# A change to a kernel

A Trainium2 kernel in raw Bass. Each change is traced through the code before it is run; then its result is given, and at the end why.

## The inputs

From the reference program:

~~~python
kernel_name = 'mk_conv_preact_d4_conv_nchw64_r2_d1e8b8'
~~~

The reference program's inputs, by name, type and shape:

~~~text
x: float32 [32, 32, 32, 32]
L0_conv_Wg: float32 [32, 8]
L0_conv_bg: float32 [8]
L0_conv_Wexp: float32 [8, 32, 32, 3, 3]
L0_conv_bexp: float32 [8, 32]
L1_conv_w_route: float32 [4, 32]
L1_conv_b_route: float32 [4]
L1_conv_w_experts: float32 [4, 32, 32, 3, 3]
L2_conv_codebook: float32 [512, 32]
L3_conv_w_grid: float32 [18, 32]
L3_conv_b_grid: float32 [18]
L3_conv_w_conv: float32 [32, 32, 3, 3]
~~~

## The kernel

This version passes the check below. Parts that the changes do not touch are left out, as marked.

~~~python
from contextlib import ExitStack
import numpy as np
import concourse.bass as bass
from concourse import mybir
ALU = mybir.AluOpType
ACT = mybir.ActivationFunctionType
AX = mybir.AxisListType
F32 = mybir.dt.float32
U32 = mybir.dt.uint32
BF16 = mybir.dt.bfloat16
F16 = mybir.dt.float16
B, C, H, W = 32, 32, 32, 32
PIX = H * W
IMG = 4
GROUPS = B // IMG
P = IMG * C
PS = 8
NV = H // PS + 1
PATCHES = NV * NV
WIN = PS + 2
G0 = NV * PS + 2
WROW = WIN * WIN
CUT = PS * WIN
E0 = 8
HALF = 4
ROWN = NV * PS * PS
E1 = 4
G1 = W + 2
TAPS = 9
DENSE = 3
GT = TAPS - DENSE
BLK = 4
NBLK = W // BLK
XB = 4
KC = NBLK // XB
XW = BLK + 1
UNIT = 4
ZR = NBLK * DENSE
CODES = 512
CCH = CODES // 128
TILES = PIX // 128
CORN = 4
CHUNKS = -(-(W + 1) * G1 // 128)
TROWS = CHUNKS * 128
XP3 = TROWS + G1 + 2
ROW = GT * CORN * C
TC = TAPS * C
EPS = 1e-5
RING = 8
GROUP_TILES = 32
WHOLE = float(3 << 22)
FAR = 100.0
PARTS = 3
INPUTS = ["x", "Wg", "bg", "Wexp", "bexp", "w_route", "b_route", "w_mix", "codebook", "codebook_t",
          "w_grid", "b_grid", "w_conv", "ident", "pick_expert", "sum_experts", "same_image",
          "code_iota", "first_rank", "grid", "row_at", "column_at", "block_at"]
def build(nc, A):
    ctx = ExitStack()
    with ctx:
        def sb(name, shape, dt=F32):
            return ctx.enter_context(nc.sbuf_tensor(name, shape, dt))
        def bank(name):
            return ctx.enter_context(nc.psum_tensor(name, [128, 512], F32))
        def sem(name):
            return ctx.enter_context(nc.semaphore(name))
        ident = sb("ident_sb", [128, 128])
        pick = sb("pick_sb", [IMG * E0, 2 * IMG, 128])
        sume = sb("sume_sb", [128, C])
        same = sb("same_sb", [128, 128])
        iota = sb("iota_sb", [128, CODES], F16)
        rank = sb("rank_sb", [PATCHES, IMG, E0])
        grid = sb("grid_sb", [128, 2, TILES * TAPS])
        w0 = sb("w0", [3 * C, 3, 2, 128])
        bexp = sb("bexp_sb", [128, 2])
        wg = sb("wg_sb", [128, IMG * E0])
        bg = sb("bg_sb", [PATCHES, IMG, E0])
        wmix = sb("wmix", [128, E1, TC])
        wroute = sb("wroute", [128, E1])
        broute = sb("broute", [128, E1])
        cb2 = sb("cb2", [128, CODES])
        negone = sb("negone", [C, 1])
        codes = sb("codes", [128, CCH * C])
        codes_b = sb("codes_b", [128, PARTS, CCH * C], BF16)
        wgrid = sb("wgrid", [128, IMG * 2 * TAPS])
        bgrid = sb("bgrid", [128, 2 * TAPS])
        wc = sb("wc", [128, 3, C])
        row_at = sb("row_at_sb", [128, 1])
        column_at = sb("column_at_sb", [128, XW])
        block_at = sb("block_at_sb", [128, NBLK])
        xres = sb("xres", [128, PIX])
        xfin = sb("xfin", [128, 2, PIX])
        stats = sb("stats", [128, 2, 6])
        mv = sb("mv", [128, 2])
        ve = sb("ve", [128, 1])
        sd = sb("sd", [128, 1])
        nr = sb("nr", [128, 4])
        xp0 = sb("xp0", [128, G0 * G0])
        arena = sb("arena", [128, IMG * PATCHES * CUT])
        xs0 = arena[0:3 * C, :].rearrange("p (i n s) -> p i n s", i=IMG, s=CUT)
        cells = arena[:, 0:IMG * TROWS].rearrange("p (i n q c) -> p i n q c", i=IMG, q=CORN, c=C)
        z = arena[:, IMG * TROWS:IMG * TROWS + TILES * IMG * ZR].rearrange("p (t i b d) -> p t i b d", t=TILES, i=IMG, b=NBLK)
        zrow = arena[0:IMG * ZR, IMG * TROWS + TILES * IMG * ZR:IMG * TROWS + TILES * IMG * ZR + PIX]
        cbsq = xfin[0:C, 1, 0:CODES]
        iota_f = xfin[:, 0, 0:CODES]
        codes_rest = xfin[:, 0, CODES:CODES + CCH * C]
        qx = arena[:, 0:PIX].rearrange("p (t c) -> p t c", c=128)
        wsum = sb("wsum", [128, PATCHES])
        feat = sb("feat", [PATCHES, 128])
        feat_t = sb("feat_t", [128, PATCHES])
        rowsum = sb("rowsum", [128, G0, NV])
        lg = sb("lg", [PATCHES, 6, IMG, E0])
        mx = sb("mx", [PATCHES, 3, IMG])
        rt_t = sb("rt_t", [IMG * E0, PATCHES])
        rtb = sb("rtb", [128, 2 * IMG, PATCHES])
        ex0 = sb("ex0", [128, IMG, 2, ROWN])
        blocks = sb("blocks", [128, 2 * NV * ROWN])
        win = blocks[:, 0:PATCHES * WROW].rearrange("p (n s) -> p n s", s=WROW)
        yc = blocks[:, 0:NV * ROWN]
        yb = blocks[:, NV * ROWN:2 * NV * ROWN]
        xp1 = sb("xp1", [128, G1 * G1])
        sm1 = sb("sm1", [128, 4, E1])
        mix = sb("mix", [128, TC])
        bd1 = sb("bd1", [128, TAPS, 128])
        xn2 = sb("xn2", [128, PIX])
        xs2 = sb("xs2", [128, IMG, 128])
        onehot = sb("onehot", [128, 2, CODES], BF16)
        onehot_t = sb("onehot_t", [128, 2, CODES], BF16)
        ident_b = sb("ident_b", [128, 128], BF16)
        top = sb("top", [128, 2, 8])
        code = sb("code", [128, 2, 8], U32)
        q2 = sb("q2", [128, PIX])
        xp3 = sb("xp3", [128, XP3])
        pos = sb("pos", [128, 2, IMG, TILES * TAPS])
        cell = sb("cell", [128, 2, IMG, TILES * TAPS])
        over = sb("over", [128, 2, IMG, TILES * TAPS])
        idx = sb("idx_sb", [128, 2, IMG, TILES, TAPS], U32)
        wq = sb("wq", [128, 2, IMG, TILES, GT * CORN])
        blk = sb("blk", [128, 2, IMG, TILES, DENSE])
        near = sb("near", [128, 2, IMG, TILES, DENSE, XW])
        tent = sb("tent", [128, 2, KC, DENSE, 128 * UNIT])
        picture = sb("picture", [128, 2, KC, XW * C])
        strip = sb("strip", [128, DENSE, XW, C])
        ring = sb("ring", [128, RING, ROW])
        pair = sb("pair", [128, GT, 2, C])
        samp = sb("samp", [128, 2, TC])
        samp_t = sb("samp_t", [128, 3, 128])
        fin = sb("fin", [128, PIX])
        P0, P1, P2, P3, P4, P5, PT, PO = [bank(f"bank{n}") for n in range(8)]
        PP = [P0, P1, P2, P3, P4]
        SCORES = [P0, P1, P3]
        CELLS = [P2, P3, P4]
        win_dram = nc.dram_tensor("windows", [IMG, C * PATCHES, WROW], F32).ap()
        sum_dram = nc.dram_tensor("window_means", [IMG, C * PATCHES], F32).ap()
        y_dram = nc.dram_tensor("y_patches", [IMG, C * PATCHES, PS * PS], F32).ap()
        table = [[nc.dram_tensor(f"cells_{h}_{i}", [TROWS, CORN * C], F32).ap() for i in range(IMG)] for h in range(2)]
        flat_dram = [[nc.dram_tensor(f"flat_{h}_{i}", [TROWS, C], F32).ap() for i in range(IMG)] for h in range(2)]
        z_dram = [[nc.dram_tensor(f"z_rows_{h}_{i}", [TILES // UNIT, ZR, 128 * UNIT], F32).ap() for i in range(IMG)]
                  for h in range(2)]
        loaded = sem("loaded")
        loaded_later = sem("loaded_later")
        zeroed = sem("zeroed")
        sq_ready = sem("sq_ready")
        norms_ready = sem("norms_ready")
        x_loaded = sem("x_loaded")
        x3_ready = sem("x3_ready")
        var_ready = sem("var_ready")
        sd_ready = sem("sd_ready")
        win_ready = sem("win_ready")
        win_out = [sem(f"win_out{i}") for i in range(IMG)]
        xs0_loaded = sem("xs0_loaded")
        wsum_ready = sem("wsum_ready")
        wsum_out = sem("wsum_out")
        feat_loaded = sem("feat_loaded")
        feat_turned = sem("feat_turned")
        feat_sb = sem("feat_sb")
        logit_ready = sem("logit_ready")
        diff_ready = sem("diff_ready")
        exp_ready = sem("exp_ready")
        route_ready = sem("route_ready")
        route_t = sem("route_t")
        route_t_sb = sem("route_t_sb")
        route_b = sem("route_b")
        conv0_done = sem("conv0_done")
        relu_done = sem("relu_done")
        gated = sem("gated")
        sum0_done = sem("sum0_done")
        yc_done = sem("yc_done")
        y_out = [sem(f"y_out{i}") for i in range(IMG)]
        y_in = sem("y_in")
        pooled = sem("pooled")
        rlog_ready = sem("rlog_ready")
        z_ready = sem("z_ready")
        ez_ready = sem("ez_ready")
        bd_ready = sem("bd_ready")
        conv1_done = sem("conv1_done")
        x2_ready = sem("x2_ready")
        xn2_ready = sem("xn2_ready")
        staged2 = sem("staged2")
        score_done = sem("score_done")
        onehot_ready = sem("onehot_ready")
        turned = sem("turned")
        turned_sb = sem("turned_sb")
        q_done = sem("q_done")
        qx_ready = sem("qx_ready")
        qx_turned = sem("qx_turned")
        xn3_ready = sem("xn3_ready")
        flat3_ready = sem("flat3_ready")
        off_done = sem("off_done")
        cells_t = sem("cells_t")
        cells_sb = sem("cells_sb")
        tabled = [sem(f"tabled{i}") for i in range(IMG)]
        idx_ready = sem("idx_ready")
        flat_out = [sem(f"flat_out{i}") for i in range(IMG)]
        rows_ready = sem("rows_ready")
        rows_turned = sem("rows_turned")
        rows_sb = sem("rows_sb")
        rows_out = [sem(f"rows_out{i}") for i in range(IMG)]
        tent_loaded = [sem(f"tent_loaded{u}") for u in range(2)]
        picture_loaded = [sem(f"picture_loaded{u}") for u in range(2)]
        tent_ready = sem("tent_ready")
        strip_done = sem("strip_done")
        consumed = sem("consumed")
        gathered = [sem(f"gathered{t}") for t in range(RING)]
        samp_ready = sem("samp_ready")
        samp_turned = sem("samp_turned")
        samp_sb = sem("samp_sb")
        conv3_done = sem("conv3_done")
        result_sb = sem("result_sb")
        fin_ready = sem("fin_ready")
        stored = [sem(f"stored{i}") for i in range(IMG)]
        block = ctx.enter_context(nc.Block())
        SLOTS = {"windows": (0, 1), "route": (1, 3), "conv1": (10, 13), "scores": (13, 14), "norm3": (16, 18),
                 "rest": (18, GROUP_TILES)}
        ROW_SLOTS = {0: {1: 3}, 1: {1: 4}, 2: {1: 5}, 3: {0: 6, 2: 7}, 4: {1: 8}}
        Y_SLOT = 9
        SCORE_SLOTS = {2: 14, 5: 15}
        @block.sync
        def _(sp):
            for dst, src in (
                (ident[:], A["ident"]), (pick[:], A["pick_expert"]), (sume[:], A["sum_experts"]),
                (same[:], A["same_image"]), (rank[:], A["first_rank"]), (grid[:], A["grid"]),
                (w0[:], A["Wexp"]), (bexp[:], A["bexp"]), (bg[:], A["bg"].partition_broadcast(PATCHES)),
                (row_at[:], A["row_at"]), (column_at[:], A["column_at"].partition_broadcast(128)),
                (block_at[:], A["block_at"].partition_broadcast(128)),
            ):
                sp.dma_start(dst, src).then_inc(loaded, 16)
            sp.wait_ge(zeroed, 1)
            for i in range(IMG):
                r = slice(C * i, C * (i + 1))
                sp.dma_start(wg[r, E0 * i:E0 * (i + 1)], A["Wg"]).then_inc(loaded, 16)
            for i in range(IMG):
                r = slice(C * i, C * (i + 1))
                sp.dma_start(wgrid[r, 2 * TAPS * i:2 * TAPS * (i + 1)], A["w_grid"]).then_inc(loaded, 16)
            def store(b, i):
                if b < 0:
                    return
                sp.wait_ge(fin_ready, IMG * b + i + 1)
                sp.dma_start(A["out"][P * b + C * i:P * b + C * (i + 1), :],
                             fin[C * i:C * (i + 1), :]).then_inc(stored[i], 16)
            def front(g):
                sp.wait_ge(wsum_ready, g + 1)
                sp.dma_start(sum_dram.rearrange("i (c n) -> (i c) n", c=C), wsum[:]).then_inc(wsum_out, 16)
                sp.wait_ge(wsum_out, 16 * (g + 1))
                sp.dma_start(feat[:].rearrange("n (i c) -> n i c", i=IMG),
                             sum_dram.rearrange("i (n c) -> n i c", c=C)).then_inc(feat_loaded, 16)
                sp.wait_ge(win_ready, g + 1)
                if g > 0:
                    sp.wait_ge(xs0_loaded, 16 * 3 * IMG * g)
                for i in range(IMG):
                    sp.dma_start(win_dram[i].rearrange("(c n) s -> c (n s)", c=C),
                                 win[C * i:C * (i + 1)].rearrange("p n s -> p (n s)")).then_inc(win_out[i], 16)
                if g > 0:
                    for i in range(IMG):
                        sp.wait_ge(tabled[i], 16 * g)
                        sp.wait_ge(flat_out[i], 16 * g)
                        sp.wait_ge(rows_out[i], 16 * g)
                for i in range(IMG):
                    sp.wait_ge(win_out[i], 16 * (g + 1))
                    for dy in range(3):
                        sp.dma_start(xs0[C * dy:C * (dy + 1), i, :, :],
                                     win_dram[i].rearrange("(p c) s -> c p s", c=C)[:, :, dy * WIN:dy * WIN + CUT]
                                     ).then_inc(xs0_loaded, 16)
                most = (NV - 1) * NV
                full = most * C // PATCHES
                for part, (rows, n0, n1, c0, c1) in enumerate(
                        ((NV - 1, 0, most, 0, full), (NV, most, PATCHES, full, C))):
                    sp.wait_ge(yc_done, NV * g + rows)
                    if part == 0 and g > 0:
                        sp.wait_ge(y_in, 16 * 2 * IMG * g)
                    for i in range(IMG):
                        sp.dma_start(y_dram[i].rearrange("(p c) s -> c p s", c=C)[:, n0:n1],
                                     yc[C * i:C * (i + 1), PS * PS * n0:PS * PS * n1].rearrange(
                                         "c (p s) -> c p s", s=PS * PS)).then_inc(y_out[i], 16)
                    for i in range(IMG):
                        sp.wait_ge(y_out[i], 16 * (2 * g + part + 1))
                        sp.dma_start(yb[C * i + c0:C * i + c1, :],
                                     y_dram[i].rearrange("(c n) s -> c (n s)", c=C)[c0:c1]).then_inc(y_in, 16)
                sp.wait_ge(cells_sb, CHUNKS * (g + 1))
                for i in range(IMG):
                    sp.dma_start(table[g % 2][i].rearrange("(n p) c -> p n c", p=128),
                                 cells[:, i].rearrange("p n q c -> p n (q c)")).then_inc(tabled[i], 16)
                for i in range(IMG):
                    sp.dma_start(flat_dram[g % 2][i].rearrange("(n p) c -> p n c", p=128),
                                 cells[:, i, :, 0, :]).then_inc(flat_out[i], 16)
                sp.wait_ge(rows_sb, 2 * (g + 1))
                for i in range(IMG):
                    sp.dma_start(z_dram[g % 2][i].rearrange("h r n -> r h n"),
                                 zrow[ZR * i:ZR * (i + 1), :].rearrange("r (h n) -> r h n", h=TILES // UNIT)
                                 ).then_inc(rows_out[i], 16)
                for i in range(IMG):
                    store(g - 1, i)
            for g in range(GROUPS):
                front(g)
            for i in range(IMG):
                store(GROUPS - 1, i)
            for i in range(IMG):
                sp.wait_ge(stored[i], 16 * GROUPS)
        @block.gpsimd
        def _(pool):
            for i in range(IMG):
                r = slice(C * i, C * (i + 1))
                pool.dma_start(wmix[r], A["w_mix"]).then_inc(loaded_later, 16)
                pool.dma_start(wroute[r], A["w_route"]).then_inc(loaded_later, 16)
            pool.dma_start(broute[:], A["b_route"].partition_broadcast(128)).then_inc(loaded_later, 16)
            pool.dma_start(cb2[0:C, :], A["codebook_t"]).then_inc(loaded_later, 16)
            pool.dma_start(codes[:].rearrange("p (k c) -> p k c", c=C),
                           A["codebook"].rearrange("(k p) c -> p k c", p=128)).then_inc(loaded_later, 16)
            pool.dma_start(iota_f, A["code_iota"]).then_inc(loaded_later, 16)
            pool.dma_start(bgrid[:], A["b_grid"].partition_broadcast(128)).then_inc(loaded_later, 16)
            for r in range(3):
                n = min(128, TC - 128 * r)
                pool.dma_start(wc[0:n, r, :], A["w_conv"][128 * r:128 * r + n, :]).then_inc(loaded_later, 16)
            for g in range(GROUPS):
                for n in range(GROUP_TILES):
                    i, t = divmod(n, TILES)
                    if t == 0:
                        pool.wait_ge(idx_ready, 2 * g + min(i, 1) + 1)
                        pool.wait_ge(tabled[i], 16 * (g + 1))
                    full = GROUP_TILES * g + n - RING + 1
                    if full > 0:
                        pool.wait_ge(consumed, full)
                    for k in range(GT):
                        pool.indirect_dma_start(
                            ring[:, n % RING, CORN * C * k:CORN * C * (k + 1)], None, table[g % 2][i],
                            bass.IndirectOffsetOnAxis(ap=idx[:, g % 2, i, t, k:k + 1], axis=0),
                        ).then_inc(gathered[n % RING], 16)
        @block.scalar
        def _(act):
            def load_x(g):
                if g == GROUPS:
                    return
                if g > 0:
                    act.wait_ge(x3_ready, g)
                act.dma_start(xres[:], A["x"][P * g:P * (g + 1), :]).then_inc(x_loaded, 16)
            def root(g, n):
                act.wait_ge(var_ready, 4 * g + n + 1)
                act.activation(sd[:], ve[:], ACT.Sqrt).then_inc(sd_ready, 1)
            def copy_result(b, n):
                N = GROUP_TILES * b + n
                i, t = divmod(n, TILES)
                r = slice(C * i, C * (i + 1))
                if t == 0 and b > 0:
                    act.wait_ge(stored[i], 16 * b)
                act.wait_ge(conv3_done, N + 1)
                act.copy(fin[r, 128 * t:128 * (t + 1)], PO[r, 0:128]).then_inc(result_sb, 1)
            def copy_samples(b, n):
                N = GROUP_TILES * b + n
                act.wait_ge(samp_turned, N + 1)
                if N > 0:
                    act.wait_ge(conv3_done, N)
                act.copy(samp_t[:, 0:2, :], PT[:, 0:256].rearrange("p (r n) -> p r n", r=2)).then_inc(samp_sb, 1)
                act.copy(samp_t[0:C, 2, :], PT[0:C, 256:384]).then_inc(samp_sb, 1)
            def load_tent(U):
                u = U % 2
                b, r = divmod(U, GROUP_TILES // UNIT)
                if b >= GROUPS:
                    return
                i, h = divmod(r, TILES // UNIT)
                if r < 2:
                    for j in range(IMG):
                        act.wait_ge(rows_out[j], 16 * (b + 1))
                if U >= 2:
                    act.wait_ge(strip_done, UNIT * (U - 1))
                src = z_dram[b % 2][i][h]
                src = bass.AP(src.tensor, src.offset, [[128 * UNIT * ZR // XB, XB], [0, H],
                                                       [1, 128 * UNIT * ZR // XB]])
                act.dma_start(tent[:, u].rearrange("p c d n -> p (c d n)"), src).then_inc(tent_loaded[u], 16)
            def load_picture(J):
                b, i = divmod(J, IMG)
                if b >= GROUPS:
                    return
                if i < 2:
                    for j in range(IMG):
                        act.wait_ge(flat_out[j], 16 * (b + 1))
                if J >= 2:
                    act.wait_ge(strip_done, TILES * (J - 1))
                src = flat_dram[b % 2][i]
                for q in range(XB):
                    at = src.offset + C * (G1 + 1 + BLK * q)
                    act.dma_start(picture[H * q:H * (q + 1), J % 2],
                                  bass.AP(src.tensor, at, [[G1 * C, H], [XB * BLK * C, KC], [1, XW * C]])
                                  ).then_inc(picture_loaded[J % 2], 16)
            def make_tent(U):
                if U >= GROUPS * GROUP_TILES // UNIT:
                    return
                act.wait_ge(tent_loaded[U % 2], 16 * (U // 2 + 1))
                for c in range(KC):
                    w = tent[:, U % 2, c].rearrange("p d n -> p (d n)")
                    act.activation(w, w, ACT.Abs, bias=row_at[:, 0:1])
                act.drain()
                for c in range(KC):
                    w = tent[:, U % 2, c].rearrange("p d n -> p (d n)")
                    act.activation(w, w, ACT.Relu, bias=1.0, scale=-1.0).then_inc(tent_ready, 1)
            def tiles(b, first, end):
                if b < 0:
                    return
                for n in range(first, end):
                    N = GROUP_TILES * b + n
                    if n > 0:
                        copy_result(b, n - 1)
                    if N % UNIT == UNIT - 1:
                        load_tent((N + 1) // UNIT + 1)
                    if N % TILES == TILES - 1:
                        load_picture((N + 1) // TILES + 1)
                    copy_samples(b, n)
                    if N % UNIT == 1:
                        make_tent(N // UNIT + 1)
                if end == GROUP_TILES:
                    copy_result(b, end - 1)
            def front(g):
                b = g - 1
                root(g, 0)
                tiles(b, *SLOTS["windows"])
                act.wait_ge(diff_ready, g + 1)
                act.activation(lg[:, 2], lg[:, 1], ACT.Exp).then_inc(exp_ready, 1)
                tiles(b, *SLOTS["route"])
                def relu(v, i):
                    n = IMG * (NV * g + v) + i
                    for h in range(2):
                        act.wait_ge(conv0_done, 2 * n + h + 1)
                        act.activation(ex0[:, i, h, :], PP[2 * (i % 2) + h][:, 0:ROWN], ACT.Relu,
                                       bias=bexp[:, h:h + 1]).then_inc(relu_done, 1)
                def sums(v):
                    act.wait_ge(sum0_done, NV * g + v + 1)
                    if v == 0:
                        for i in range(IMG):
                            act.wait_ge(win_out[i], 16 * (g + 1))
                    act.copy(yc[:, v * ROWN:(v + 1) * ROWN], P4[:, 0:ROWN]).then_inc(yc_done, 1)
                for v in range(NV):
                    for i in range(IMG):
                        if v > 0 and i == 0:
                            sums(v - 1)
                        relu(v, i)
                        if i in ROW_SLOTS[v]:
                            n = ROW_SLOTS[v][i]
                            tiles(b, n, n + 1)
                sums(NV - 1)
                tiles(b, Y_SLOT, Y_SLOT + 1)
                root(g, 1)
                act.wait_ge(z_ready, g + 1)
                act.activation(sm1[:, 2, :], sm1[:, 1, :], ACT.Exp, scale=-1.0).then_inc(ez_ready, 1)
                tiles(b, *SLOTS["conv1"])
                root(g, 2)
                tiles(b, *SLOTS["scores"])
                act.wait_ge(xn2_ready, g + 1)
                def stage(t, i):
                    n = IMG * (TILES * g + t) + i
                    if n >= IMG:
                        act.wait_ge(score_done, n - IMG + 1)
                    act.copy(xs2[0:C, i, :], xn2[C * i:C * (i + 1), 128 * t:128 * (t + 1)]).then_inc(staged2, 1)
                def turn(t, i):
                    n = IMG * (TILES * g + t) + i
                    act.wait_ge(turned, n + 1)
                    if n >= 2:
                        act.wait_ge(q_done, n - 1)
                    act.copy(onehot_t[:, i % 2, :], P2[:, :]).then_inc(turned_sb, 1)
                def codes_out(t):
                    act.wait_ge(q_done, IMG * (TILES * g + t + 1))
                    act.copy(qx[:, t, :], P4[:, 0:128]).then_inc(qx_ready, 1)
                for i in range(IMG):
                    stage(0, i)
                for t in range(TILES):
                    for i in range(IMG):
                        if t < TILES - 1:
                            stage(t + 1, i)
                        turn(t, i)
                        if i == 1 and t > 0:
                            codes_out(t - 1)
                    if t in SCORE_SLOTS:
                        tiles(b, SCORE_SLOTS[t], SCORE_SLOTS[t] + 1)
                codes_out(TILES - 1)
                root(g, 3)
                act.wait_ge(xn3_ready, g + 1)
                act.copy(xn2[:].rearrange("p (h w) -> p h w", w=W),
                         xp3[:, 0:G1 * G1].rearrange("p (h w) -> p h w", w=G1)[:, 1:H + 1, 1:W + 1]
                         ).then_inc(flat3_ready, 1)
                if g > 0:
                    for i in range(IMG):
                        act.wait_ge(tabled[i], 16 * g)
                for k in range(CHUNKS):
                    act.wait_ge(cells_t, CHUNKS * g + k + 1)
                    act.copy(cells[:, :, k], CELLS[k % 3][:].rearrange("p (q i c) -> p i q c", q=CORN, i=IMG)
                             ).then_inc(cells_sb, 1)
                load_x(g + 1)
                tiles(b, *SLOTS["norm3"])
                for h in range(2):
                    act.wait_ge(rows_turned, 2 * g + h + 1)
                    act.copy(zrow[:, 512 * h:512 * (h + 1)], PP[h][0:IMG * ZR, :]).then_inc(rows_sb, 1)
                tiles(b, *SLOTS["rest"])
                if g == 0:
                    for n in range(2):
                        load_tent(n)
                        load_picture(n)
                    make_tent(0)
            load_x(0)
            for g in range(GROUPS):
                front(g)
            tiles(GROUPS - 1, 0, GROUP_TILES)
        @block.vector
        def _(dve):
            def norm(g, n, src, dst):
                for h in range(2):
                    dve.bn_stats(stats[:, h, :], src[:, h * 512:(h + 1) * 512])
                dve.drain()
                dve.bn_aggr(mv[:], stats[:])
                dve.drain()
                dve.tensor_scalar(ve[:], mv[:, 1:2], EPS, None, ALU.add).then_inc(var_ready, 1)
                dve.wait_ge(sd_ready, 4 * g + n + 1)
                dve.reciprocal(nr[:, 0:1], sd[:])
                dve.drain()
                dve.tensor_tensor(nr[:, 1:2], ve[:], nr[:, 0:1], ALU.mult)
                dve.drain()
                dve.tensor_scalar(nr[:, 2:3], nr[:, 1:2], sd[:], 0.5, ALU.add, ALU.mult)
                dve.drain()
                dve.reciprocal(nr[:, 3:4], nr[:, 2:3])
                dve.drain()
                return dve.tensor_scalar(dst, src if len(dst.shape) == 2 else src.rearrange("p (h w) -> p h w", w=W),
                                         mv[:, 0:1], nr[:, 3:4], ALU.subtract, ALU.mult)
            dve.memset(wg[:], 0.0)
            dve.memset(wgrid[:], 0.0)
            dve.memset(xp0[:], 0.0)
            dve.drain()
            dve.sem_inc(zeroed, 1)
            def prepare():
                for t in (xp1[:], xp3[:], bd1[:], xs2[:], cb2[C:2 * C, :], cb2[2 * C:, :]):
                    dve.memset(t, 0.0)
                dve.drain()
                dve.memset(xs2[C:C + 1, :, :], 1.0)
                dve.memset(negone[:], -1.0)
                dve.wait_ge(loaded_later, LOADS_LATER)
                dve.tensor_copy(iota[:], iota_f)
                dve.tensor_copy(ident_b[:], ident[:])
                g = grid[:].rearrange("p a (t k) -> p a t k", k=TAPS)
                bias = bgrid[:].rearrange("p (k a) -> p a k", a=2).unsqueeze(2)
                dve.tensor_tensor(g, g, bias.broadcast_to([128, 2, TILES, TAPS]), ALU.add)
                for k in range(PARTS):
                    dve.tensor_copy(codes_b[:, k, :], codes[:] if k == 0 else codes_rest)
                    dve.drain()
                    if k < PARTS - 1:
                        dve.tensor_tensor(codes_rest, codes[:] if k == 0 else codes_rest, codes_b[:, k, :],
                                          ALU.subtract)
                        dve.drain()
                dve.tensor_tensor(cbsq, cb2[0:C, :], cb2[0:C, :], ALU.mult).then_inc(sq_ready, 1)
                dve.wait_ge(norms_ready, 1)
                dve.tensor_copy(cb2[C:C + 1, :], P5[C:C + 1, :])
                dve.tensor_scalar(cb2[0:C, :], cb2[0:C, :], 2.0, None, ALU.mult)
            def samples(b, n):
                N = GROUP_TILES * b + n
                i, t = divmod(n, TILES)
                s = n % RING
                dve.wait_ge(gathered[s], 16 * GT * (N // RING + 1))
                q = ring[:, s, :].rearrange("p (n c) -> p n c", c=C)
                w = wq[:, b % 2, i, t, :].unsqueeze(2)
                dve.tensor_tensor(q, q, w.broadcast_to([128, GT * CORN, C]), ALU.mult)
                dve.wait_ge(strip_done, N + 1)
                w = near[:, b % 2, i, t].rearrange("p d x -> p (d x)").unsqueeze(2)
                dve.tensor_tensor(strip[:].rearrange("p d x c -> p (d x) c"),
                                  P5[:, 0:DENSE * XW * C].rearrange("p (n c) -> p n c", c=C),
                                  w.broadcast_to([128, DENSE * XW, C]), ALU.mult)
                dve.drain()
                q = ring[:, s, :].rearrange("p (k y n) -> p k y n", k=GT, y=2)
                dve.tensor_tensor(pair[:].rearrange("p k x c -> p k (x c)"), q[:, :, 0], q[:, :, 1], ALU.add
                                  ).then_inc(consumed, 1)
                if N >= 2:
                    dve.wait_ge(samp_turned, N - 1)
                y = samp[:, n % 2, :].rearrange("p (k c) -> p k c", c=C)
                dve.tensor_reduce(y[:, GT:TAPS], strip[:].rearrange("p d x c -> p d c x"), AX.X, ALU.add)
                dve.drain()
                dve.tensor_tensor(y[:, 0:GT], pair[:, :, 0], pair[:, :, 1], ALU.add).then_inc(samp_ready, 1)
            def add_x(b, i):
                dve.wait_ge(result_sb, GROUP_TILES * b + TILES * (i + 1))
                r = slice(C * i, C * (i + 1))
                dve.tensor_tensor(fin[r, :], fin[r, :], xfin[r, b % 2, :], ALU.add).then_inc(fin_ready, 1)
            def tiles(b, first, end):
                if b < 0:
                    return
                for n in range(first, end):
                    samples(b, n)
                    if n % TILES == 1 and n > TILES:
                        add_x(b, n // TILES - 1)
                if end == GROUP_TILES:
                    add_x(b, IMG - 1)
            def front(g):
                b = g - 1
                dve.wait_ge(x_loaded, 16 * (g + 1))
                grid0 = xp0[:].rearrange("p (h w) -> p h w", w=G0)
                norm(g, 0, xres[:], grid0[:, 1:H + 1, 1:W + 1])
                dve.drain()
                a = xp0[:]
                dve.tensor_reduce(rowsum[:], bass.AP(a.tensor, a.offset, [a.ap[0], [G0, G0], [PS, NV], [1, WIN]]),
                                  AX.X, ALU.add)
                dve.drain()
                a = rowsum[:]
                dve.tensor_reduce(wsum[:].rearrange("p (v h) -> p v h", h=NV),
                                  bass.AP(a.tensor, a.offset, [a.ap[0], [PS * NV, NV], [1, NV], [NV, WIN]]),
                                  AX.X, ALU.add)
                dve.drain()
                dve.tensor_scalar(wsum[:], wsum[:], 1.0 / (WIN * WIN), None, ALU.mult).then_inc(wsum_ready, 1)
                for v in range(NV):
                    a = grid0[:, PS * v:PS * v + WIN, :]
                    m = dve.tensor_copy(win[:, NV * v:NV * (v + 1), :].rearrange("p n (r q) -> p n r q", q=WIN),
                                        bass.AP(a.tensor, a.offset, [a.ap[0], [PS, NV], [G0, WIN], [1, WIN]]))
                m.then_inc(win_ready, 1)
                tiles(b, *SLOTS["windows"])
                if g == 0:
                    dve.wait_ge(loaded, LOADS)
# ... lines 627 to 634 left out
                def per_image(t):
                    return t.unsqueeze(2).broadcast_to([PATCHES, IMG, E0])
# ... lines 637 to 655 left out
                if g == 0:
                    prepare()
                tiles(b, *SLOTS["route"])
                dve.drain()
                def gate(v, i):
                    n = IMG * (NV * g + v) + i
                    dve.wait_ge(relu_done, 2 * (n + 1))
                    e = ex0[:, i].rearrange("p h (n s) -> p h n s", s=PS * PS)
                    r = rtb[:, 2 * i:2 * i + 2, NV * v:NV * (v + 1)].unsqueeze(3)
                    dve.tensor_tensor(e, e, r.broadcast_to([128, 2, NV, PS * PS]), ALU.mult).then_inc(gated, 1)
                for v in range(NV):
                    for i in range(IMG):
                        if i in ROW_SLOTS[v]:
                            n = ROW_SLOTS[v][i]
                            tiles(b, n, n + 1)
                        gate(v, i)
                tiles(b, Y_SLOT, Y_SLOT + 1)
                dve.wait_ge(y_in, 16 * 2 * IMG * (g + 1))
                for v in range(H // PS):
# ... lines 675 to 698 left out
                for i in range(IMG):
                    r = slice(C * i, C * (i + 1))
                    dve.tensor_copy(bd1[r, :, r], mix[r, :].rearrange("p (k o) -> p k o", o=C)).then_inc(bd_ready, 1)
                tiles(b, *SLOTS["conv1"])
                for h in range(2):
                    dve.wait_ge(conv1_done, 2 * g + h + 1)
# ... lines 705 to 709 left out
                norm(g, 2, xres[:], xn2[:]).then_inc(xn2_ready, 1)
                tiles(b, *SLOTS["scores"])
                def pair_of_units(t, i):
                    n = IMG * (TILES * g + t) + i
# ... lines 714 to 725 left out
                for t in range(TILES):
                    pair_of_units(t, 0)
                    pair_of_units(t, 2)
                    if t in SCORE_SLOTS:
                        tiles(b, SCORE_SLOTS[t], SCORE_SLOTS[t] + 1)
                for h in range(2):
                    c = slice(512 * h, 512 * (h + 1))
# ... lines 733 to 743 left out
                dve.tensor_copy(xfin[:, g % 2, :], xres[:]).then_inc(x3_ready, 1)
                tiles(b, *SLOTS["norm3"])
                dve.wait_ge(off_done, g + 1)
                def cells_of(i, j):
# ... lines 748 to 816 left out
                dve.drain()
                tiles(b, *SLOTS["rest"])
            for g in range(GROUPS):
                front(g)
            tiles(GROUPS - 1, 0, GROUP_TILES)
        @block.tensor
        def _(pe):
            def convolve(b, n):
                N = GROUP_TILES * b + n
                i = n // TILES
                pe.wait_ge(samp_sb, 2 * (N + 1))
                if N > 0:
                    pe.wait_ge(result_sb, N)
                for r in range(3):
                    k = min(128, TC - 128 * r)
                    m = pe.matmul(PO[C * i:C * (i + 1), 0:128], wc[0:k, r, :], samp_t[0:k, r, :],
                                  start=(r == 0), stop=(r == 2))
                m.then_inc(conv3_done, 1)
            def turn_samples(b, n):
                N = GROUP_TILES * b + n
                pe.wait_ge(samp_ready, N + 1)
                for r in range(3):
                    k = min(128, TC - 128 * r)
                    m = pe.transpose(PT[0:k, 128 * r:128 * (r + 1)], samp[:, n % 2, 128 * r:128 * r + k], ident[:])
                m.then_inc(samp_turned, 1)
            def strips(N):
                if N >= GROUPS * GROUP_TILES:
                    return
                U, J = N // UNIT, N // TILES
                pe.wait_ge(tent_ready, KC * (U + 1))
                pe.wait_ge(picture_loaded[J % 2], 16 * XB * (J // 2 + 1))
                at = slice(128 * (N % UNIT), 128 * (N % UNIT + 1))
                for d in range(DENSE):
                    for c in range(KC):
                        m = pe.matmul(P5[:, XW * C * d:XW * C * (d + 1)], tent[:, U % 2, c, d, at], picture[:, J % 2, c],
                                      start=(c == 0), stop=(c == KC - 1))
                m.then_inc(strip_done, 1)
            def tiles(b, first, end):
                if b < 0:
                    return
                for n in range(first, end):
                    if n > 0:
                        convolve(b, n - 1)
                    turn_samples(b, n)
                    strips(GROUP_TILES * b + n + 1)
                if end == GROUP_TILES:
                    convolve(b, end - 1)
            def front(g):
                b = g - 1
                tiles(b, *SLOTS["windows"])
                pe.wait_ge(feat_loaded, 16 * (g + 1))
                if g == 0:
# ... lines 869 to 881 left out
                if g == 0:
                    pe.wait_ge(sq_ready, 1)
                    pe.matmul(P5[C:C + 1, :], negone[:], cbsq, start=True, stop=True).then_inc(norms_ready, 1)
                tiles(b, *SLOTS["route"])
                pe.wait_ge(xs0_loaded, 16 * 3 * IMG * (g + 1))
                pe.wait_ge(route_ready, 2 * g + 2)
                def conv(v, i):
                    n = IMG * (NV * g + v) + i
                    if n >= 2:
                        pe.wait_ge(relu_done, 2 * (n - 1))
                    for h in range(2):
                        for dx in range(3):
                            a = xs0[:, i, NV * v:NV * (v + 1), dx:CUT]
                            a = bass.AP(a.tensor, a.offset, [a.ap[0], [CUT, NV], [WIN, PS], [1, PS]])
                            m = pe.matmul(PP[2 * (i % 2) + h][:, 0:ROWN], w0[:, dx, h, :], a,
                                          start=(dx == 0), stop=(dx == 2))
                        m.then_inc(conv0_done, 1)
                def add_up(v):
                    pe.wait_ge(gated, IMG * (NV * g + v + 1))
                    if NV * g + v > 0:
                        pe.wait_ge(yc_done, NV * g + v)
                    for h in range(2):
                        for i in range(IMG):
                            m = pe.matmul(P4[C * i:C * (i + 1), 0:ROWN], sume[:], ex0[:, i, h, :],
                                          start=(h == 0), stop=(h == 1))
                    m.then_inc(sum0_done, 1)
                for v in range(NV):
                    for i in range(IMG):
                        conv(v, i)
                        if v > 0 and i == 0:
                            add_up(v - 1)
                        if i in ROW_SLOTS[v]:
                            n = ROW_SLOTS[v][i]
                            tiles(b, n, n + 1)
                add_up(NV - 1)
                tiles(b, Y_SLOT, Y_SLOT + 1)
                pe.wait_ge(pooled, g + 1)
                pe.matmul(P0[:, 0:E1], same[:], sm1[:, 3, :], start=True, stop=True).then_inc(rlog_ready, 1)
                pe.wait_ge(bd_ready, IMG * (g + 1))
                grid1 = xp1[:].rearrange("p (h w) -> p h w", w=G1)
                first, end = SLOTS["conv1"]
                for h in range(2):
                    for k in range(TAPS):
# ... lines 925 to 930 left out
                tiles(b, first + 2, end)
                tiles(b, *SLOTS["scores"])
                pe.wait_ge(x2_ready, 2 * (g + 1))
                def scores(t, i):
                    n = IMG * (TILES * g + t) + i
                    pe.wait_ge(staged2, n + 1)
                    if n >= 3:
                        pe.wait_ge(onehot_ready, n - 2)
                    pe.matmul(SCORES[(IMG * t + i + 1) % 3][:, :], xs2[:, i, :], cb2[:], start=True, stop=True).then_inc(score_done, 1)
                def turn(t, i):
                    n = IMG * (TILES * g + t) + i
                    pe.wait_ge(onehot_ready, n + 1)
                    if n > 0:
                        pe.wait_ge(turned_sb, n)
                    for c in range(CCH):
                        m = pe.matmul(P2[:, 128 * c:128 * (c + 1)], onehot[:, i % 2, 128 * c:128 * (c + 1)],
                                      ident_b[:], start=True, stop=True)
                    m.then_inc(turned, 1)
                def pick_code(t, i):
                    n = IMG * (TILES * g + t) + i
                    pe.wait_ge(turned_sb, n + 1)
                    if i == 0 and TILES * g + t > 0:
                        pe.wait_ge(qx_ready, TILES * g + t)
                    for c in range(CCH):
                        for k in range(PARTS):
                            m = pe.matmul(P4[:, C * i:C * (i + 1)], onehot_t[:, i % 2, 128 * c:128 * (c + 1)],
                                          codes_b[:, k, C * c:C * (c + 1)],
                                          start=(c == 0 and k == 0), stop=(c == CCH - 1 and k == PARTS - 1))
                    m.then_inc(q_done, 1)
                for t in range(TILES):
                    for i in range(IMG):
                        scores(t, i)
                        if i == 3 or t > 0:
                            turn(t if i == 3 else t - 1, (i - 3) % IMG)
                        if t > 0:
                            pick_code(t - 1, i)
                    if t - 1 in SCORE_SLOTS:
                        tiles(b, SCORE_SLOTS[t - 1], SCORE_SLOTS[t - 1] + 1)
                for t in range(TILES):
                    if t == 0:
# ... lines 971 to 988 left out
                for k in range(CHUNKS):
# ... lines 990 to 994 left out
                    m.then_inc(cells_t, 1)
                tiles(b, *SLOTS["norm3"])
                pe.wait_ge(rows_ready, g + 1)
                for t in range(TILES):
                    m = pe.transpose(PP[t // 4][0:IMG * ZR, 128 * (t % 4):128 * (t % 4 + 1)],
                                     z[:, t].rearrange("p i b d -> p (i b d)"), ident[:])
                    if t % 4 == 3:
                        m.then_inc(rows_turned, 1)
                tiles(b, *SLOTS["rest"])
                if g == 0:
                    strips(0)
            for g in range(GROUPS):
                front(g)
            tiles(GROUPS - 1, 0, GROUP_TILES)
LOADS = 16 * (12 + 2 * IMG)
LOADS_LATER = 16 * (2 * IMG + 5 + 3)
def constants():
# ... lines 1012 to 1025 left out
    return {
        "ident": np.eye(128, dtype=f),
        "pick_expert": pick,
        "sum_experts": np.tile(np.eye(C, dtype=f), (HALF, 1)),
        "same_image": np.kron(np.eye(IMG, dtype=f), np.ones((C, C), f)),
        "code_iota": np.tile(np.arange(CODES, dtype=f), (128, 1)),
        "first_rank": np.tile(np.arange(E0, 0, -1, dtype=f), (PATCHES, IMG, 1)),
# ... lines 1033 to 1037 left out
def kernel(**inputs):
# ... lines 1039 to 1059 left out
    aps = {k: nc.dram_tensor(f"in_{k}", arrays[f"in_{k}"].shape, mybir.dt.from_np(arrays[f"in_{k}"].dtype),
                             kind="ExternalInput").ap() for k in INPUTS}
    aps["out"] = nc.dram_tensor("out", (B * C, PIX), F32, kind="ExternalOutput").ap()
# ... lines 1063 to 1066 left out
~~~

## The check

Each version is built for the chip and then run in the instruction-level simulator with its race detector on. The run must end, and the outputs must be finite and agree with the reference within bounds. A version can fail by a data race, a semaphore race, a deadlock, NaN or inf, wrong values, a read of memory that it has not written, or a refusal by the build. The simulator fills memory that was never written with NaN and refuses most reads of bytes that still belong to an earlier tile. The race detector takes semaphore waits and drains, with what follows from them, as order. Queue order serves between TensorE's matmuls and transposes, except in the row-tile case below; on another engine it does not order a compute instruction's write after an earlier compute instruction's read, whatever the distance. It also counts as data races, when nothing orders them, two engines on one PSUM bank and 32-partition quadrant, reads included; two matmuls from different row tiles of one tiling mode into one bank and quadrant; and two Pool instructions in which different Q7 cores both read or both write the same 16 partitions, the cores being counted from each operand's start partition. A wait on an engine's compute instruction covers its earlier compute instructions. Most reads of SBUF or PSUM bytes last written under another tensor's name are refused, padding included.

## Change 1, to the kernel above

~~~diff
--- before.py
+++ after.py
@@ -229,11 +229,11 @@
         fin_ready = sem("fin_ready")
         stored = [sem(f"stored{i}") for i in range(IMG)]
         block = ctx.enter_context(nc.Block())
-        SLOTS = {"windows": (0, 1), "route": (1, 3), "conv1": (10, 13), "scores": (13, 14), "norm3": (16, 18),
-                 "rest": (18, GROUP_TILES)}
-        ROW_SLOTS = {0: {1: 3}, 1: {1: 4}, 2: {1: 5}, 3: {0: 6, 2: 7}, 4: {1: 8}}
-        Y_SLOT = 9
-        SCORE_SLOTS = {2: 14, 5: 15}
+        SLOTS = {"windows": (0, 2), "route": (2, 5), "conv1": (15, 17), "scores": (17, 18), "norm3": (25, 28),
+                 "rest": (28, GROUP_TILES)}
+        ROW_SLOTS = {0: {1: 5, 3: 6}, 1: {1: 7, 3: 8}, 2: {1: 9, 3: 10}, 3: {1: 11, 3: 12}, 4: {1: 13}}
+        Y_SLOT = 14
+        SCORE_SLOTS = {0: 18, 1: 19, 2: 20, 3: 21, 4: 22, 5: 23, 6: 24}
         @block.sync
         def _(sp):
             for dst, src in (
~~~

### Trace

1. Diff, one hunk.
 - `SLOTS`: windows 0-1, route 2-4, conv1 15-16, scores 17, norm3 25-27, rest 28-31.
 - `ROW_SLOTS`: two tiles per row at i=1 and i=3 (5..12), and 13 in row 4. `Y_SLOT` becomes 14.
 - `SCORE_SLOTS`: one tile after each t=0..6 (18..24).
 - No buffer, bank or index formula changes. What moves is where tiles of group b=g-1 sit inside `front(g)` on ACT, DVE and PE, and with them every wait inside `tiles`.

2. Coverage. In queue order the indices are 0,1 | 2,3,4 | 5..13 | 14 | 15,16 | 17 | 18..24 | 25,26,27 | 28..31, so each appears once. PE handles conv1 partly in left-out lines and then runs `tiles(b, first + 2, end)`, now range(17,17), which is empty. What the left-out lines do with first and first+1 is not shown. PE's `t - 1 in SCORE_SLOTS` reaches keys 0..6 at t=1..7, so none is missed.

3. Do the row slots at i=3 block? ACT runs `relu(v, 3)` before the tile, and PE runs `conv(v, 3)` before it. DVE runs the tile before `gate(v, 3)`. PE's `turn_samples` waits `samp_ready` N+1, which DVE reaches after gate(v,2), and that gate needs only relu(v,2). `conv(v, 3)` waits for the relu two units back. `strip_done` N+1 comes from PE's preceding tile. No cycle.

4. Do the dense score slots block the engines? Take tile 18 (t=0). DVE runs it after pair_of_units(0,2), and its strip came with PE's tile 17. PE reaches tile 18 at the end of t=1, after `scores(1, 3)`, which needs five `onehot_ready` increments in this group. DVE gives the fifth after its own tile 18 without needing PE's tile 18. ACT staged (1,*) before its tile 18. The printed counts let this through; the inside of `pair_of_units` is partly left out.

5. PSUM: tiles use P5, PT and PO. The printed front code for g>0 uses P0..P4 (the P5 norms matmul runs only at g=0). The moved tiles therefore meet no new bank partner in printed lines.

6. ACT `tiles` also carries prefetches: `if N % UNIT == UNIT - 1: load_tent((N + 1) // UNIT + 1)` and `if N % TILES == TILES - 1: load_picture((N + 1) // TILES + 1)`. Which of them reach into the next group?
 - Pictures, g=1, b=0: n=7 gives J=2, n=15 gives J=3, n=23 gives J=24//8+1=4. `divmod(4, IMG)` is (1,0), so that is group 1's own picture.
 - Tents: n=23 gives U=7, still group 0. n=27 gives U=28//4+1=8, which is (1,0), group 1's own rows.

7. What does J=4 wait for? `if i < 2: for j in range(IMG): act.wait_ge(flat_out[j], 16 * (b + 1))`, with the inner b=1, so flat_out[j] >= 32. SP increments `flat_out` once per front, after `sp.wait_ge(cells_sb, CHUNKS * (g + 1))`. Front(0) gives 16; front(1)'s share needs cells_sb >= 2*CHUNKS.

8. Who raises `cells_sb`? Only ACT: `act.copy(cells[:, :, k], ...).then_inc(cells_sb, 1)`, placed in `front` after the whole score loop, `codes_out(TILES - 1)`, `root(g, 3)` and the `flat3_ready` copy. Tile 23 is now `SCORE_SLOTS[5]`, inside that loop. ACT at g=1, t=5 thus sits on flat_out[j] >= 32 while holding the second CHUNKS copies behind the wait in its own instruction stream. SP cannot pass its `cells_sb` wait, so flat_out stays at 16. Could another engine supply the increment? `flat_out` is incremented on SP alone, and `cells_sb` on ACT alone. The cycle closes.

9. Was this order met before? With the old slots, 23 and 27 lay in "rest" (18..31), after the `cells_sb` and `rows_sb` copies, so both prefetch waits could be satisfied. The change moves them ahead of their producers.

10. The second case: n=27 is now in norm3 (25-27). `load_tent(8)` waits `rows_out[j]` >= 32, SP issues that after `rows_sb` >= 4, and ACT's `rows_sb` copies follow `tiles(b, *SLOTS["norm3"])`. This is a cycle as well, though ACT stops at tile 23 first.

11. Can a race come earlier? `table`, `flat_dram`, `z_dram`, `idx`, `wq`, `near` and `xfin` alternate by group parity, and, apart from the prefetches for the next group, which wait for `flat_out` or `rows_out`, tiles of b read parity b%2 while front g writes the other. In tile order, `tent` and `picture` stay guarded by `strip_done`. `samp`, `ring` and `fin` keep their counts. No printed line opens a race before the stop.

12. Forecast: ACT blocks for ever in front(1) at tile 23 on `flat_out`, on every schedule, with the `rows_out` cycle behind it. The run ends in deadlock.

Verdict before the run: it deadlocks (chance of passing: 2 in 100).

### Result

The version deadlocked.

~~~text
DeadlockException: Deadlock detected!
simulate(): machine quiescent with 8 timeline(s) still parked — deadlock:
  Core 0: SP waits for ACT, ACT waits for SP.
  Core 0: SP is stuck at I-204 (DMACopy, kernel.py:300): cells_sb (Sem157) is 9 and must be >= 18. ACT I-6539 (TensorCopy, kernel.py:502) would add 1, but comes 40 instructions after I-6476, where ACT is stuck; 62 more instructions would add to it.
  Core 0: ACT is stuck at I-6476 (EventSemaphore, just before kernel.py:400): flat_out0 (Sem163) is 16 and must be >= 32. SP I-208 (DMACopy, kernel.py:303) would add 16, but comes 4 instructions after I-204, where SP is stuck; 6 more instructions would add to it.
  Core 0: PE is stuck at I-18989 (EventSemaphore, just before kernel.py:939): staged2 (Sem145) is 60 and must be >= 61. ACT I-6487 (TensorCopy, kernel.py:470) would add 1, but comes 9 instructions after I-6476, where ACT is stuck; 195 more instructions would add to it.
  Core 0: PL is stuck at I-1387 (EventSemaphore, just before kernel.py:343): idx_ready (Sem162) is 2 and must be >= 3. DVE I-11710 (TensorScalarPtr, kernel.py:768) would add 1, but comes 84 instructions after I-11600, where DVE is stuck; 13 more instructions would add to it.
  Core 0: DVE is stuck at I-11600 (TensorScalarPtr, kernel.py:724): turned (Sem148) is 57 and must be >= 58. PE I-18996 (Matmult, kernel.py:946) would add 1, but comes 6 instructions after I-18989, where PE is stuck; 198 more instructions would add to it.
~~~

## Trying a fix

Steps 8 and 10 found it: ACT stops at `flat_out0` 16 of 32 while SP needs `cells_sb` at 18 and has 9. Tile 23 must follow the `cells_sb` copies, and tile 27 the `rows_sb` copies, so `norm3` takes 23 to 26 and `rest` starts at 27.

~~~diff
--- before.py
+++ after.py
@@ -230,9 +230,9 @@
         stored = [sem(f"stored{i}") for i in range(IMG)]
         block = ctx.enter_context(nc.Block())
-        SLOTS = {"windows": (0, 2), "route": (2, 5), "conv1": (15, 17), "scores": (17, 18), "norm3": (25, 28),
-                 "rest": (28, GROUP_TILES)}
+        SLOTS = {"windows": (0, 2), "route": (2, 5), "conv1": (15, 17), "scores": (17, 18), "norm3": (23, 27),
+                 "rest": (27, GROUP_TILES)}
         ROW_SLOTS = {0: {1: 5, 3: 6}, 1: {1: 7, 3: 8}, 2: {1: 9, 3: 10}, 3: {1: 11, 3: 12}, 4: {1: 13}}
         Y_SLOT = 14
-        SCORE_SLOTS = {0: 18, 1: 19, 2: 20, 3: 21, 4: 22, 5: 23, 6: 24}
+        SCORE_SLOTS = {0: 18, 1: 19, 2: 20, 3: 21, 4: 22}
         @block.sync
         def _(sp):
~~~

Each index still occurs once. At tile 23 ACT has issued all nine `cells_sb` copies of its group, so SP can raise `flat_out`; at tile 27 the `rows_sb` copies are issued too. The `strip_done` counts, 24 for picture 4 and 28 for tent 8, come from PE's tiles 22 and 26. The left-out lines and the groups that the failed run never reached remain a risk, but tiles already ran at all these places, so passing is likely. Chance of passing: 88 in 100.

The patched version passed the check.

The run confirms that the patched version ends without a race; it was not run on a chip. The patch cures the fault: the waits stay and their producers come first. "Tile 23 must follow" is too strong: only the `load_picture` call in it must, and in tile 27 only the `load_tent` call, so those calls could be delayed instead. Given up are score slots 5 and 6, and 27 in `norm3`. No run tested the move of 27 alone.

## Why change 1 failed

Queue order and semaphore waits decide the case: an engine may not wait for something that depends on a later instruction in its own stream. In the first kernel tiles 23 and 27 lay in "rest", which placed their next-group prefetches after the copies on which they depend.

A chip would hang too (not run): the cycle needs no particular timing, and the Trainium skill's hang page names unsatisfiable semaphore waits as a usual cause.

The trace in hindsight. Step 8 decided the case, on steps 6 and 7, and the message bears them out. Step 6's list is incomplete: tile 31 also reaches into the next group, with picture 5 and tent 9, but it lies in "rest" in every version, after both sets of copies.

Step 10 named a second cycle, which the failing run did not reach. The patched version lacks it because 27 is in "rest".

Steps 2 and 4 leaned on left-out lines. The first result settles much of step 4's doubt: `staged2` at 60 means that ACT had staged through t=6 of group 1, so the earlier score slots did not block. Step 11's freedom from races rested on printed lines, and the stopped run covered just the part before the hang. The patched version ran to the end without a race, though with tiles 23, 24 and 27 in other places.

To carry over. When software-pipelined work is moved earlier in an engine's stream, evaluate every wait inside it, those of a prefetch with the index that crosses into the next group included, and check that what the wait needs does not depend on an instruction later in that same stream.
